# Moving the last two blocks' second-norm transposes and gate work into the start of the expert phase, with batch 1's choice rounds rescheduled

A Trainium2 kernel in raw Bass, reviewed for correctness before it was run.

## The reference

~~~python
import numpy as np
import jax
import jax.numpy as jnp
def _softmax(x, axis=-1):
    return jax.nn.softmax(x, axis=axis)
def _gelu(x):
    return jax.nn.gelu(x, approximate=True)
def _silu(x):
    return jax.nn.silu(x)
def _sigmoid(x):
    return jax.nn.sigmoid(x)
def _layernorm(x, axis=-1, eps=1e-05):
    m = jnp.mean(x, axis=axis, keepdims=True)
    v = jnp.var(x, axis=axis, keepdims=True)
    return (x - m) / jnp.sqrt(v + eps)
def _scatter_add(tgt, idx, src, axis=0):
    return tgt.at[idx].add(src)
def _segment_sum(src, seg, n):
    return jax.ops.segment_sum(src, seg, n)
kernel_name = 'mk_xattn_ffn_d1_seqx_r2_a49de9'
def setup_inputs(seed: int=0):
    np.random.seed(seed)
    _w = jnp.asarray
    def _rec_inputs():
        import jax
        import jax.numpy as jnp
        _rk = jax.random.key(seed)
        x = -0.0002928 + 1 * jax.random.normal(jax.random.fold_in(_rk, 1), (2, 2048, 512), jnp.float32)
        _lenS = 2048 - jax.random.randint(jax.random.fold_in(_rk, 7), (2,), 0, max(1, 2048 // 4) + 1, jnp.int32)
        _lenS2 = 77 - jax.random.randint(jax.random.fold_in(_rk, 8), (2,), 0, max(1, 77 // 4) + 1, jnp.int32)
        _ctx_768P = jax.random.normal(jax.random.fold_in(_rk, 11), (2, 16, 384), jnp.float32)
        _ctx_768c = jax.random.dirichlet(jax.random.fold_in(_rk, 511), 0.3 * jnp.ones((16,), jnp.float32), (2, 77))
        _ctx_768t = jnp.einsum('bsk,bkd->bsd', _ctx_768c, _ctx_768P)
        _ctx_768t = _ctx_768t * jax.lax.rsqrt(jnp.mean(jnp.square(_ctx_768t)) + 1e-12) * 0.953939
        ctx_768 = 2.09791e-05 + 1.00001 * (_ctx_768t + 0.3 * jax.random.normal(jax.random.fold_in(_rk, 611), (2, 77, 384), jnp.float32))
        return (x, ctx_768)
    x, ctx_768 = _rec_inputs()
    def _L0_xattn_setup():
        import jax, jax.numpy as jnp
        import numpy as np
        H = 8
        D = 64
        SCALE = D ** (-0.5)
        key = jax.random.key(seed)
        ks = jax.random.split(key, 7)
        B, Nq, Nkv = (2, 1024, 1024)
        Cq, Ck, I = (512, 384, H * D)
        return {'x': jax.random.normal(ks[0], (B, Nq, Cq), jnp.float32), 'context': jax.random.normal(ks[1], (B, Nkv, Ck), jnp.float32), 'Wq': jax.random.normal(ks[2], (Cq, I), jnp.float32) * Cq ** (-0.5), 'Wk': jax.random.normal(ks[3], (Ck, I), jnp.float32) * Ck ** (-0.5), 'Wv': jax.random.normal(ks[4], (Ck, I), jnp.float32) * Ck ** (-0.5), 'Wo': jax.random.normal(ks[5], (I, Cq), jnp.float32) * I ** (-0.5), 'bo': jnp.zeros((Cq,), jnp.float32)}
    _L0_xattn_all = _L0_xattn_setup()
    _L0_xattn_in = {k: v for k, v in _L0_xattn_all.items() if k in ('Wq', 'Wk', 'Wv', 'Wo', 'bo')}
    del _L0_xattn_all
    def _L0_ffn_setup():
        import jax, jax.numpy as jnp
        import numpy as np
        NUM_EXPERTS = 8
        EXPERT_CAPACITY = 2.0
        DIM = 512
        HIDDEN_DIM = 2048
        key = jax.random.key(seed)
        k_x, k_g, k_w1, k_w2 = jax.random.split(key, 4)
        n, t, d, f, e = (8, 512, DIM, HIDDEN_DIM, NUM_EXPERTS)
        x = jax.random.normal(k_x, (n, t, d), dtype=jnp.float32)
        gate_w = jax.random.normal(k_g, (e, d), dtype=jnp.float32) * 0.02
        w1 = jax.random.normal(k_w1, (e, d, f), dtype=jnp.float32) * 0.02
        w2 = jax.random.normal(k_w2, (e, f, d), dtype=jnp.float32) * 0.02
        return {'x': x, 'gate_w': gate_w, 'w1': w1, 'w2': w2}
    _L0_ffn_all = _L0_ffn_setup()
    _L0_ffn_in = {k: v for k, v in _L0_ffn_all.items() if k in ('gate_w', 'w1', 'w2')}
    del _L0_ffn_all
    return {'x': x, 'ctx_768': ctx_768, 'L0_xattn_Wq': _L0_xattn_in['Wq'], 'L0_xattn_Wk': _L0_xattn_in['Wk'], 'L0_xattn_Wv': _L0_xattn_in['Wv'], 'L0_xattn_Wo': _L0_xattn_in['Wo'], 'L0_xattn_bo': _L0_xattn_in['bo'], 'L0_ffn_gate_w': _L0_ffn_in['gate_w'], 'L0_ffn_w1': _L0_ffn_in['w1'], 'L0_ffn_w2': _L0_ffn_in['w2']}
def reference(x, ctx_768, L0_xattn_Wq, L0_xattn_Wk, L0_xattn_Wv, L0_xattn_Wo, L0_xattn_bo, L0_ffn_gate_w, L0_ffn_w1, L0_ffn_w2):
    import jax
    import jax.numpy as jnp
    def _L0_xattn_ref(x, context, Wq, Wk, Wv, Wo, bo):
        import jax, jax.numpy as jnp
        import numpy as np
        H = 8
        D = 64
        SCALE = D ** (-0.5)
        B, Nq, _ = x.shape
        Nkv = context.shape[1]
        q = (x @ Wq).reshape(B, Nq, H, D)
        k = (context @ Wk).reshape(B, Nkv, H, D)
        v = (context @ Wv).reshape(B, Nkv, H, D)
        sim = jnp.einsum('bihd,bjhd->bhij', q, k) * SCALE
        attn = jax.nn.softmax(sim, axis=-1)
        out = jnp.einsum('bhij,bjhd->bihd', attn, v).reshape(B, Nq, H * D)
        return out @ Wo + bo
    def _L0_ffn_ref(x, gate_w, w1, w2):
        import jax, jax.numpy as jnp
        import numpy as np
        NUM_EXPERTS = 8
        EXPERT_CAPACITY = 2.0
        DIM = 512
        HIDDEN_DIM = 2048
        n, t, d = x.shape
        e = gate_w.shape[0]
        k = int(EXPERT_CAPACITY * t / e)
        scores = jnp.einsum('ntd,ed->nte', x, gate_w)
        probs = jax.nn.softmax(scores, axis=-1)
        g, m = jax.lax.top_k(probs.transpose(0, 2, 1), k)
        batch_idx = jnp.arange(n)[:, None, None]
        xin = x[batch_idx, m]
        h = jnp.einsum('nekd,edf->nekf', xin, w1)
        h = jax.nn.gelu(h, approximate=False)
        h = jnp.einsum('nekf,efd->nekd', h, w2)
        out_tok = g[..., None] * h
        out = jnp.zeros((n, t, d), dtype=x.dtype).at[batch_idx, m].add(out_tok)
        return out
    x = x + _L0_xattn_ref(_layernorm(x, axis=-1), ctx_768, L0_xattn_Wq, L0_xattn_Wk, L0_xattn_Wv, L0_xattn_Wo, L0_xattn_bo)
    x = x + _L0_ffn_ref(_layernorm(x, axis=-1), L0_ffn_gate_w, L0_ffn_w1, L0_ffn_w2)
    return x
_drawn_inputs = setup_inputs
def setup_inputs(seed=0):
    import zlib
    import numpy as np
    out = dict(_drawn_inputs(seed))
    spreads = {'L0_xattn_bo': (0.0, 0.1)}
    factors = {}
    for name, (base, spread) in spreads.items():
        noise = np.random.default_rng([zlib.crc32(name.encode()), seed]).standard_normal(out[name].shape)
        drawn = base * np.exp(spread * noise) if base else spread * noise
        out[name] = jnp.asarray(drawn.astype(out[name].dtype))
    for name, factor in factors.items():
        out[name] = (out[name] * factor).astype(out[name].dtype)
    return out
~~~

## The kernel before

This version passed the check below.

Parts that the change does not touch are left out, as marked.

~~~python
import concourse.bass as bass
from concourse import mybir
from concourse.alu_op_type import AluOpType as ALU
from contextlib import ExitStack
F32 = mybir.dt.float32
F32R = mybir.dt.float32r
BF16 = mybir.dt.bfloat16
U32 = mybir.dt.uint32
ACT = mybir.ActivationFunctionType
AX = mybir.AxisListType
P = 128
B, S, D = 2, 2048, 512
H, HD = 8, 64
J, CK = 77, 384
E, F = 8, 2048
CAP = 2 * S // E
KD, KC, KF = D // P, CK // P, F // P
HJ = H * J
HALF = HJ // 2
MAIN, REST = 6 * J, 2 * J
PAIR = 2 * J
CH = [(c * P, min(P, HJ - c * P)) for c in range(-(-HJ // P))]
NCH = len(CH)
WC = NCH * P
TPB = 2
NT = S // P
NBLK = B * NT // TPB
COLS = B * E
CT = CAP // P
EPS = 1e-5
CAND = 3
ROUNDS = 15
NV = 5
def xattn_expert_choice(nc, x, ctx, wq, wk, wv, wo, bo, gate_w, w1, w2, out):
    xn2_rows = nc.dram_tensor("xn2_rows", (B * S, D), F32, kind="Internal").ap()
# ... lines 36 to 40 left out
    with top:
        def sb(scope, name, shape, dt=F32):
            return scope.enter_context(nc.sbuf_tensor(name, shape, dt))
        def sem(name):
            return top.enter_context(nc.semaphore(name))
# ... lines 46 to 60 left out
        XB = sb(top, "XB", [P, 2, TPB, D])
        XN = sb(top, "XN", [P, TPB, D])
# ... lines 63 to 71 left out
        ps = top.enter_context(nc.psum_tensor("ps", [P, 8, 512], F32))
# ... lines 73 to 99 left out
        G, GF = 4, KF // 4
# ... lines 101 to 105 left out
        AH = sb(attn, "AH", [P, B, KD, HJ], F32R)
        AL = sb(attn, "AL", [P, B, KD, HJ], F32R)
        BH = sb(attn, "BH", [P, B, NCH, D], F32R)
        BL = sb(attn, "BL", [P, B, NCH, D], F32R)
# ... lines 110 to 123 left out
        CONSTS = 9
# ... lines 125 to 148 left out
        d_x1 = [sem(f"d_x1{i}") for i in range(2)]
        d_xn2 = [sem(f"d_xn2{i}") for i in range(2)]
        (v_st1, v_mv1, g_ve1, g_rs1, g_nb1, a_xn, p_xT, a_xTh, v_xTl, p_s, v_max, v_nmax, a_exp, v_rec, g_prob,
         p_pT, a_tails, v_tails, a_pTh, v_pTl, p_o, g_xr, v_x1, v_st2, v_mv2, g_ve2, g_rs2, g_nb2, a_xn2, p_xn2T,
         a_xn2T, p_g, v_gmax, v_gsub, a_gexp, v_gsum, v_grec, v_gate) = (sem(n) for n in (
             "v_st1 v_mv1 g_ve1 g_rs1 g_nb1 a_xn p_xT a_xTh v_xTl p_s v_max v_nmax a_exp v_rec g_prob "
             "p_pT a_tails v_tails a_pTh v_pTl p_o g_xr v_x1 v_st2 v_mv2 g_ve2 g_rs2 g_nb2 a_xn2 p_xn2T a_xn2T p_g "
             "v_gmax v_gsub a_gexp v_gsum v_grec v_gate").split())
        def sp_setup(sp):
# ... lines 158 to 191 left out
        def pe_setup(pe):
# ... lines 193 to 228 left out
            for n, (kind, b, c) in enumerate(folds):
# ... lines 230 to 236 left out
                else:
                    lo, hi = c * P, (c + 1) * P
                    ts = [t for t in range(KD) if t * PAIR < hi and (t + 1) * PAIR > lo]
                    for t in ts:
                        last = nc.tensor.matmul(ps[:, 2 * (n % 4), :], vx[:, b, t, lo:hi], wo_sb[:, t, :],
                                                start=(t == ts[0]), stop=(t == ts[-1]))
                last.then_inc(p_fold, 1)
        def act_setup(act):
            act_normalise(act, XB[:, 0], rs1, nb1, XN, g_nb1, a_xn, 0)
            act_xTh(act, 0)
            for n in range(len(folds)):
# ... lines 248 to 250 left out
        def dve_setup(dve):
# ... lines 252 to 262 left out
            for m, (dst, step, bank) in enumerate(((kx, 0, 2), (vx, PAIR, 4))):
# ... lines 264 to 266 left out
                for t in range(KD):
                    for h in range(2):
                        at = step * t + h * J
                        last = nc.vector.tensor_copy(
                            dst[h * HD:(h + 1) * HD, :, t, at:at + J],
                            ps[h * HD:(h + 1) * HD, bank + t // 2,
                               (t % 2) * B * J:(t % 2 + 1) * B * J].rearrange("p (b j) -> p b j", b=B))
# ... lines 274 to 286 left out
        XR = sb(tiles, "XR", [P, 2, TPB, D])
        PR = sb(tiles, "PR", [P, TPB, H, J])
        pTh = sb(tiles, "pTh", [P, TPB, NCH, P], F32R)
        pTl = sb(tiles, "pTl", [P, TPB, NCH, P], F32R)
        X1 = sb(tiles, "X1", [P, 2, TPB, D])
        XN2 = sb(tiles, "XN2", [P, 2, TPB, D])
        xn2T = sb(tiles, "xn2T", [P, TPB, D])
        st2 = sb(tiles, "st2", [P, TPB, 6])
        mv2 = sb(tiles, "mv2", [P, TPB, 2])
        rs2 = sb(tiles, "rs2", [P, TPB])
        ve2 = sb(tiles, "ve2", [P, TPB])
        nb2 = sb(tiles, "nb2", [P, TPB])
        nmax = sb(tiles, "nmax", [P, TPB, H])
        smax = sb(tiles, "smax", [P, TPB, H])
# ... lines 301 to 307 left out
        FIRST, LAST = -1, NBLK
        LOOP = (4, NBLK // B + 2)
# ... lines 310 to 317 left out
        def transposed(i, has):
            return has(i + 1) and not at(i, -1)
        def tile_scores(t):
            return ps[:, 2 * t:2 * t + 2, 0:HALF].rearrange("p s (h j) -> p s h j", j=J)
        TAIL = CH[-1][1]
        tails = ps[0:TAIL, 1:3, HALF:HALF + P]
        gate_sc = ps[:, 3, HALF:HALF + TPB * E].rearrange("p (t e) -> p t e", e=E)
        gate_sc7 = ps[:, 7, 0:TPB * E].rearrange("p (t e) -> p t e", e=E)
        (s_init, s_bits, s_cand, s_hit, s_cnt, s_tot, s_kept, s_best, s_thr, s_link, s_mask, s_before, s_placed, s_vals, h_hot,
         h_used, h_found, h_fsum, h_idx) = (sem(n) for n in (
             "s_init s_bits s_cand s_hit s_cnt s_tot s_kept s_best s_thr s_link s_mask s_before s_placed s_vals h_hot "
             "h_used h_found h_fsum h_idx").split())
        SLOTS = 3
        GATED = NBLK // B + 2
        CHOICE = GATED + ROUNDS // SLOTS
        def at(i, n):
            return isinstance(i, int) and i == n
        def round_at(i, slot):
            if not isinstance(i, int):
                return None
            k = (i - GATED) * SLOTS + slot - (SLOTS - 1)
            return k if 0 <= k < ROUNDS else None
        def choice(bank):
            inside, sums = ps[:, bank, 128:128 + E * NT], ps[:, bank, 256:256 + E * NT]
            return inside, sums, ps[:, bank, 384:384 + E * CAND], ps[:, bank, 416:416 + NV * CT]
        BANK = (0, 7)
# ... lines 344 to 356 left out
        def dve_narrow(dve, b, k):
            n = b * ROUNDS + k + 1
            counts = choice(round_bank(b, k))[2].rearrange("p (e m) -> p e m", m=CAND)
            dve.wait_ge(s_tot, n)
# ... lines 361 to 366 left out
        def dve_round(dve, b, k):
            n = b * ROUNDS + k + 1
            if k == 0:
                dve.wait_ge(v_gate, (b + 1) * (NBLK // B))
# ... lines 371 to 392 left out
        def pe_round(pe, b, k):
            pe.wait_ge(s_cnt, b * ROUNDS + k + 1)
            nc.tensor.matmul(choice(round_bank(b, k))[2], ones_bf[:], cnt[:], start=True, stop=True).then_inc(s_tot, 1)
        def dve_masks(dve, b):
            dve_narrow(dve, b, ROUNDS - 1)
            dve.wait_ge(s_thr, (b + 1) * ROUNDS)
            nc.vector.tensor_tensor(tied[:], probs[:, b], spread(thr), ALU.is_equal)
            link(nc.vector.tensor_tensor(above[:], probs[:, b], spread(thr), ALU.is_gt))
# ... lines 401 to 503 left out
        def sp_attention(sp):
            def step(i, u, half, has):
# ... lines 506 to 512 left out
                for kind, n in lanes:
# ... lines 514 to 525 left out
                    else:
                        to1, to2, done = out_blk[n], xn2_blk[n], sp.snap(n + 1)
                        sp.wait_ge(v_x1, done)
                        sp.dma_start(to1, X1[:, u]).then_inc(d_x1[u], 16)
                        sp.wait_ge(a_xn2, done)
                        sp.dma_start(to2, XN2[:, u]).then_inc(d_xn2[u], 16)
            def has_(has, n):
                return has(n) if isinstance(n, int) else True
# ... lines 534 to 548 left out
        def pool_rstd(pool, mv, ve, rs, nb, ready, mid, scaled, done, used, n):
            pool.wait_ge(ready, n + 1)
            if not isinstance(n, int) or n > 0:
                pool.wait_ge(used, n)
            pool.tensor_tensor(nb[:], mv[:, :, 0], minus_c[:], ALU.mult)
# ... lines 554 to 558 left out
        def pool_gather(pool, i, first):
            if not first:
                passed(pool, f_rows, i * CT * 16)
            pool.wait_ge(h_idx, i + 1)
            pool.tensor_copy(gidx[:], flat_idx[:, bass.ds(i * CT, CT)]).then_inc(f_gidx, 1)
            passed(pool, f_gidx, i + 1)
            if first:
                pool.wait_ge(a_xn, NBLK)
                for u in range(2):
                    pool.wait_ge(d_xn2[u], 16 * NBLK // B // 2)
            else:
                passed(pool, f_tr, i * KD)
# ... lines 571 to 575 left out
        def pool_attention(pool):
            def step(i, u, half, has):
                if has(i - 1):
                    if at(i, 1):
                        pool.wait_ge(d_bo, 16 * TPB)
                    pool.wait_ge(d_xr[1 - u], 16 * half + 16 * u)
                    pool.tensor_tensor(XR[:, 1 - u], XR[:, 1 - u], bo_rows[:], ALU.add).then_inc(g_xr, 1)
                if at(i, NBLK):
                    pool_gather(pool, 0, True)
                if has(i - 2):
                    pool_rstd(pool, mv2, ve2, rs2, nb2, v_mv2, g_ve2, g_rs2, g_nb2, a_xn2, i - 2)
                if has(i + 2):
                    pool_rstd(pool, mv1, ve1, rs1, nb1, v_mv1, g_ve1, g_rs1, g_nb1, a_xn, i + 2)
# ... lines 589 to 594 left out
        def act_gate_exp(act, n):
            act.wait_ge(v_gsub, n + 1)
            nc.scalar.activation(gexp[:], gsub[:], ACT.Exp).then_inc(a_gexp, 1)
        def act_xn2T(act, n):
            act.wait_ge(p_xn2T, n + 1)
            nc.scalar.activation(xn2T[:], ps[:, 6:8, :], ACT.Copy).then_inc(a_xn2T, 1)
        def act_normalise(act, src, rs, nb, dst, ready, done, n):
            act.wait_ge(ready, n + 1)
            for t in range(TPB):
# ... lines 604 to 609 left out
        def act_attention(act):
# ... lines 611 to 615 left out
                                                accum_out=ssum[:, t * H + h:t * H + h + 1])
                last.then_inc(a_exp, 1)
            def step(i, u, half, has):
                if has(i - 1):
                    act.wait_ge(p_pT, i)
                    nc.scalar.activation(pTh[0:TAIL, :, NCH - 1, :], tails, ACT.Copy).then_inc(a_tails, 1)
                    nc.scalar.activation(pTh[:, :, 0:NCH - 1, :],
                                         ps[:, 6:8, :].rearrange("p t (c q) -> p t c q", q=P),
                                         ACT.Copy).then_inc(a_pTh, 1)
                if has(i - 3):
                    act_gate_exp(act, i - 3)
                if has(i):
                    exp(i, 0)
                if transposed(i, has):
                    act_xTh(act, i + 1)
                if has(i - 2):
                    if not isinstance(i, int) or i >= 4:
                        act.wait_ge(d_xn2[u], 16 * half - 16)
                    act_normalise(act, X1[:, u], rs2, nb2, XN2[:, u], g_nb2, a_xn2, i - 2)
                if has(i):
                    exp(i, 1)
                if has(i + 2):
                    act_normalise(act, XB[:, u], rs1, nb1, XN, g_nb1, a_xn, i + 2)
                if has(i - 2):
                    act_xn2T(act, i - 2)
            steps(act, step)
        def stats(src, st, done):
            for t in range(TPB):
                last = nc.vector.bn_stats(st[:, t, :], src[:, t, :])
            last.then_inc(done, 1)
        def aggregate(st, mv, done):
            for t in range(TPB):
                last = nc.vector.bn_aggr(mv[:, t, :], st[:, t, :])
            last.then_inc(done, 1)
        def dve_gate_scores(dve, n, scores):
            dve.wait_ge(p_g, n + 1)
            nc.vector.tensor_reduce(gmax[:], scores, AX.X, ALU.max).then_inc(v_gmax, 1)
            dve.wait_ge(v_gmax, n + 1)
            nc.vector.tensor_tensor(gsub[:], scores, gmax[:].unsqueeze(2).broadcast_to([P, TPB, E]),
                                    ALU.subtract).then_inc(v_gsub, 1)
        def dve_gate(dve, n):
            dve.wait_ge(a_gexp, n + 1)
            nc.vector.tensor_reduce(gsum[:], gexp[:], AX.X, ALU.add).then_inc(v_gsum, 1)
            dve.wait_ge(v_gsum, n + 1)
            nc.vector.reciprocal(grec[:], gsum[:]).then_inc(v_grec, 1)
            dve.wait_ge(v_grec, n + 1)
            b, pair = n // (NBLK // B), n % (NBLK // B) if isinstance(n, int) else n & (NBLK // B - 1)
# ... lines 663 to 668 left out
        def dve_x1(dve, n, u, stored):
            dve.wait_ge(p_o, n + 1)
            dve.wait_ge(g_xr, n + 1)
            if stored is not None:
                dve.wait_ge(d_x1[u], stored)
            nc.vector.tensor_tensor(X1[:, u], ps[:, 4:6, :], XR[:, u], ALU.add).then_inc(v_x1, 1)
        def dve_xTl(dve, n):
            dve.wait_ge(a_xTh, n + 1)
            nc.vector.tensor_tensor(xTl[:], ps[:, 6:8, :], xTh[:].bitcast(F32), ALU.subtract).then_inc(v_xTl, 1)
        def dve_attention(dve):
# ... lines 679 to 685 left out
            def step(i, u, half, has):
                if round_at(i, 0) is not None:
                    dve_round(dve, 0, round_at(i, 0))
                if at(i, CHOICE + 1):
                    dve_places(dve, 0, 1)
                    dve_rows(dve, 0)
                if has(i - 1):
# ... lines 693 to 697 left out
                    nc.vector.tensor_tensor(pTl[:, :, 0:NCH - 1, :],
                                            ps[:, 6:8, :].rearrange("p t (c q) -> p t c q", q=P),
                                            pTh[:, :, 0:NCH - 1, :].bitcast(F32), ALU.subtract).then_inc(v_pTl, 1)
                if round_at(i, 1) is not None:
                    dve_round(dve, 0, round_at(i, 1))
                if has(i - 3) and not at(i, CHOICE + 1):
                    dve_gate_scores(dve, i - 3, gate_sc)
                if has(i - 2):
                    dve_x1(dve, i - 2, u, 16 * half - 16 if not isinstance(i, int) or i >= 4 else None)
                if at(i, CHOICE + 1):
                    dve_vals(0, 0, 1)
                    dve_one_hot(0)
                    dve_found(dve, 0, BANK[0])
                    dve_gate_scores(dve, i - 3, gate_sc)
                if has(i):
                    maximum(i, 0)
                if has(i - 2):
                    dve.wait_ge(v_x1, i - 1)
                    stats(X1[:, u], st2, v_st2)
                if has(i + 2):
                    dve.wait_ge(d_x[u], 16 * half + 32)
# ... lines 719 to 727 left out
                if has(i + 2):
                    dve.wait_ge(v_st1, i + 3)
                if at(i, CHOICE):
                    dve.wait_ge(p_s, 2 * i + 2)
                    dve_masks(dve, 0)
# ... lines 733 to 736 left out
                if has(i - 3):
                    dve_gate(dve, i - 3)
                if transposed(i, has):
                    dve_xTl(dve, i + 1)
                if has(i):
                    for t in range(TPB):
                        dve.wait_ge(a_exp, 2 * i + t + 1)
                        nc.vector.reciprocal(srec[:, t * H:(t + 1) * H],
                                             ssum[:, t * H:(t + 1) * H]).then_inc(v_rec, 1)
                if round_at(i, 2) is not None:
                    dve_round(dve, 0, round_at(i, 2))
                if at(i, GATED + 1):
                    dve_gate_parts(0)
                if at(i, CHOICE):
                    dve_chosen(dve, 0)
            steps(dve, step)
            dve_x1(dve, NBLK - 1, (NBLK - 1) % 2, 16 * (NBLK // 2 - 1))
            dve.wait_ge(v_x1, NBLK)
            stats(X1[:, (NBLK - 1) % 2], st2, v_st2)
            dve.wait_ge(g_nb2, NBLK - 1)
            dve.wait_ge(v_st2, NBLK)
            aggregate(st2, mv2, v_mv2)
        def pe_xT():
# ... lines 760 to 763 left out
            last.then_inc(p_xT, 1)
        def pe_gate(scores):
            for t in range(TPB):
                for dk in range(KD):
                    last = nc.tensor.matmul(scores[:, t, :], xn2T[:, t, dk * P:(dk + 1) * P], gwT[:, dk, :],
                                            start=(dk == 0), stop=(dk == KD - 1))
            last.then_inc(p_g, 1)
        def pe_xn2T(u):
            for t in range(TPB):
                for dk in range(KD):
                    last = nc.tensor.transpose(ps[:, 6 + t, dk * P:(dk + 1) * P],
                                               XN2[:, u, t, dk * P:(dk + 1) * P], ident[:])
            last.then_inc(p_xn2T, 1)
        def pe_attention(pe):
            def three(psum, pairs, **kw):
# ... lines 779 to 783 left out
                return last
            def second_norm(i, u, has):
                pe.wait_ge(a_xn2, i - 1)
                if has(i + 1):
                    pe.wait_ge(v_xTl, i + 2)
                pe_xn2T(u)
            def step(i, u, half, has):
                if round_at(i - 1, 2) is not None:
                    pe_round(pe, 0, round_at(i - 1, 2))
                if at(i, CHOICE + 1):
                    pe_before(pe, 0, 1)
                if has(i - 1):
                    pe.wait_ge(g_prob, 2 * i - 1)
                    if has(i - 3):
                        pe.wait_ge(a_xn2T, i - 2)
                    elif has(i):
                        pe.wait_ge(v_xTl, i + 1)
# ... lines 801 to 808 left out
                if has(i - 3):
                    pe.wait_ge(a_xn2T, i - 2)
                    pe_gate(gate_sc)
                if round_at(i, 0) is not None:
                    pe_round(pe, 0, round_at(i, 0))
                if at(i, 0):
                    pe.wait_ge(e_lo, len(folds))
                if has(i):
# ... lines 817 to 824 left out
                    for t in range(TPB):
                        for part in range(2):
                            if has(i - 1) and (t, part) == (0, 1):
                                pe.wait_ge(v_tails, i)
                            if has(i - 3) and (t, part) == (1, 1):
                                pe.wait_ge(v_gsub, i - 2)
                            if round_at(i, 1) is not None and (t, part) == (1, 1):
                                pe_round(pe, 0, round_at(i, 1))
                            last = three(ps[:, 2 * t + part, 0:HALF],
# ... lines 834 to 843 left out
                if has(i - 1):
# ... lines 845 to 848 left out
                    if isinstance(n, int):
                        batch = n // (NBLK // B)
                        base = [(batch * NCH + c) * D for c in range(NCH)]
                    else:
                        base0 = pe.snap(n // (NBLK // B) * (NCH * D))
                        base = [base0 + c * D for c in range(NCH)]
                    fh, fl = (m[:].rearrange("p b k n -> p (b k n)") for m in (BH, BL))
                    for t in range(TPB):
                        last = three(ps[:, 4 + t, :],
                                     [(pTh[0:k, t, c, :], pTl[0:k, t, c, :],
                                       fh[0:k, bass.ds(base[c], D)], fl[0:k, bass.ds(base[c], D)])
                                      for c, (_, k) in enumerate(CH)])
                        if t == 0 and has(i - 2) and not at(i, NBLK):
                            second_norm(i, u, has)
                        if t == 0 and at(i, CHOICE):
                            pe.wait_ge(a_exp, 2 * i + 1)
                            pe_before(pe, 0, 0)
                        if t == 0 and at(i, CHOICE + 1):
                            pe.wait_ge(s_vals, 1)
                            pe_lookup(pe, 0, BANK[0])
                    last.then_inc(p_o, 1)
                elif has(i - 2):
                    second_norm(i, u, has)
                if at(i, CHOICE + 1):
                    second_norm(i, u, has)
            steps(pe, step)
        tiles.close()
        attn.close()
        ffn = ExitStack()
        SLOTS1, SLOTS2 = 4, 8
        w1h = sb(ffn, "w1h", [P, SLOTS1, KD, P], F32R)
        w1l = sb(ffn, "w1l", [P, SLOTS1, KD, P], F32R)
        w2h = sb(ffn, "w2h", [P, SLOTS2, D], F32R)
        w2l = sb(ffn, "w2l", [P, SLOTS2, D], F32R)
        eTh = sb(ffn, "eTh", [P, 2, KD, CAP], F32R)
        eTl = sb(ffn, "eTl", [P, 2, KD, CAP], F32R)
        hf = sb(ffn, "hf", [P, 2, CAP])
        hh = sb(ffn, "hh", [P, 4, CAP], F32R)
        hl = sb(ffn, "hl", [P, 4, CAP], F32R)
        Y = sb(ffn, "Y", [P, CT, D])
        flat_eTh = eTh[:].rearrange("p b k n -> p (b k n)")
        flat_eTl = eTl[:].rearrange("p b k n -> p (b k n)")
        EB = KD * CAP
        def columns(eng, body):
            body(0, True)
            body(1, True)
            with eng.Fori(2, COLS - 1, 1) as i:
                body(i, True)
            body(COLS - 1, False)
        ROUNDS_AT = range(2, 2 + ROUNDS)
        CHOICE_AT = ROUNDS_AT[-1] + 1
        LOOKUP = 3
        TURNS = tuple(range(KF // 2, KF, 2))
        def sp_experts(sp):
            for g in range(2, G):
                sp_weights(sp, 0, 0, g, True)
            with sp.Fori(1, COLS, 1) as i:
                for g in range(G):
                    sp_weights(sp, i, i & (E - 1), g, True)
        def pool_experts(pool):
            def body(i, more):
                if more:
                    pool_gather(pool, i + 1, False)
                pool.tensor_copy(sidx[:], flat_idx[:, bass.ds(i * CT, CT)]).then_inc(f_sidx, 1)
                passed(pool, f_sidx, i + 1)
                for c in range(CT):
                    if c < CT // 2:
                        passed(pool, f_yd, i * (CT // 2) + c + 1)
                    else:
                        passed(pool, f_ya, i * (CT // 2) + c - CT // 2 + 1)
                    pool.indirect_dma_start(out=out_rows,
                                            out_offset=bass.IndirectOffsetOnAxis(ap=sidx[:, c:c + 1], axis=0),
                                            in_=Y[:, c, :], in_offset=None, compute_op=ALU.add,
                                            ).then_inc(f_scat, 16)
                passed(pool, f_scat, (i + 1) * CT * 16)
                pool.sem_inc(f_yfree, 1)
            pool_rstd(pool, mv2, ve2, rs2, nb2, v_mv2, g_ve2, g_rs2, g_nb2, a_xn2, NBLK - 1)
            for u in range(2):
                pool.wait_ge(d_xn2[u], 16 * NBLK // 2)
                pool.wait_ge(d_x1[u], 16 * NBLK // 2)
            columns(pool, body)
        def act_experts(act):
            def weights(i, f, wait1, wait2):
                g, j = divmod(f, GF)
                if j == 0:
                    act.wait_ge(f_raw[g % 2], 64 * i + 32 * (g // 2 + 1))
                if wait1 is not None:
                    act.wait_ge(f_up, wait1)
                nc.scalar.activation(w1h[:, f % SLOTS1], w1_raw[:, g % 2, :, j * P:(j + 1) * P],
                                     ACT.Copy).then_inc(f_w1h, 1)
                if wait2 is not None:
                    act.wait_ge(f_down, wait2)
                nc.scalar.activation(w2h[:, f % SLOTS2], w2_raw[:, g % 2, j, :], ACT.Copy).then_inc(f_w2h, 1)
            def token_chunk(i, k, bank):
                act.wait_ge(f_tr, i * KD + k + 1)
                half = (i & 1) * EB
                nc.scalar.activation(flat_eTh[:, bass.ds(half + k * CAP, CAP)], ps[:, bank, :],
                                     ACT.Copy).then_inc(f_eTh, 1)
            def body(i, more):
                for f in range(KF):
                    if f + 2 < KF:
                        weights(i, f + 2, i * KF + f - 1 if f >= 2 else None,
                                i * KF + f - 5 if f >= 6 else None)
                    elif more:
                        weights(i + 1, f + 2 - KF, i * KF + f - 1, i * KF + f - 5)
                    act.wait_ge(f_up, i * KF + f + 1)
                    if f >= 2:
                        act.wait_ge(f_h, i * KF + f - 1)
                    nc.scalar.activation(hf[:, f % 2, :], ps[:, 4 + f % 2, :], ACT.Gelu).then_inc(f_gelu, 1)
                    if at(i, 0) and f == 0:
                        act_gate_exp(act, NBLK - 2)
                        act_xn2T(act, NBLK - 1)
                    if at(i, 0) and f == 2:
                        act_gate_exp(act, NBLK - 1)
                    if more and f - 1 in TURNS:
                        token_chunk(i + 1, TURNS.index(f - 1), 6)
                act.wait_ge(f_yfree, i + 1)
                for c in range(CT // 2, CT):
                    if c < CT - 1:
                        act.wait_ge(f_out, i * (CT - 1) + c + 1)
                    else:
                        act.wait_ge(f_down, (i + 1) * KF)
                    nc.scalar.activation(Y[:, c, :], ps[:, c, :], ACT.Copy,
                                         scale=flat_gate[:, bass.ds(i * CT + c, 1)]).then_inc(f_ya, 1)
            act.wait_ge(p_o, NBLK)
            for f in range(2):
                weights(0, f, None, None)
            for k in range(KD):
                token_chunk(0, k, k)
            u = (NBLK - 1) % 2
            act.wait_ge(d_xn2[u], 16 * (NBLK // 2 - 1))
            act_normalise(act, X1[:, u], rs2, nb2, XN2[:, u], g_nb2, a_xn2, NBLK - 1)
            columns(act, body)
        def dve_experts(dve):
            def weights(f, n):
                g, j = divmod(f, GF)
                dve.wait_ge(f_w1h, n + 1)
                nc.vector.tensor_tensor(w1l[:, f % SLOTS1], w1_raw[:, g % 2, :, j * P:(j + 1) * P],
                                        w1h[:, f % SLOTS1].bitcast(F32), ALU.subtract).then_inc(f_w1l, 1)
                dve.wait_ge(f_w2h, n + 1)
                nc.vector.tensor_tensor(w2l[:, f % SLOTS2], w2_raw[:, g % 2, j, :],
                                        w2h[:, f % SLOTS2].bitcast(F32), ALU.subtract).then_inc(f_w2l, 1)
            def token_chunk(i, k, bank):
                dve.wait_ge(f_eTh, i * KD + k + 1)
                at = bass.ds((i & 1) * EB + k * CAP, CAP)
                nc.vector.tensor_tensor(flat_eTl[:, at], ps[:, bank, :], flat_eTh[:, at].bitcast(F32),
                                        ALU.subtract).then_inc(f_eTl, 1)
            def body(i, more):
                for f in range(KF):
                    if f + 2 < KF or more:
                        weights((f + 2) % KF, i * KF + f + 2)
                    dve.wait_ge(f_gelu, i * KF + f + 1)
                    if f >= 4:
                        dve.wait_ge(f_down, i * KF + f - 3)
                    nc.vector.tensor_copy(hh[:, f % 4], hf[:, f % 2, :]).then_inc(f_hh, 1)
                    dve.wait_ge(f_hh, i * KF + f + 1)
                    nc.vector.tensor_tensor(hl[:, f % 4], hf[:, f % 2, :], hh[:, f % 4].bitcast(F32),
                                            ALU.subtract).then_inc(f_h, 1)
                    if more and f == LOOKUP - 2:
                        dve_one_hot(i + 1)
                    if more and f == LOOKUP:
                        dve_found(dve, i + 1, BANK[1])
                    if at(i, 0) and f == 0:
                        dve_gate(dve, NBLK - 2)
                        dve_vals(0, 1, E)
                    if at(i, 0) and f == 1:
                        dve_gate_scores(dve, NBLK - 1, gate_sc7)
                    if at(i, 0) and f == 2:
                        dve_gate(dve, NBLK - 1)
                    q = i * KF + f if isinstance(i, int) else None
                    if q in ROUNDS_AT:
                        dve_round(dve, 1, q - ROUNDS_AT[0])
                    if q == CHOICE_AT:
                        dve_masks(dve, 1)
                    if q == CHOICE_AT + 2:
                        dve_chosen(dve, 1)
                    if q == CHOICE_AT + 4:
                        dve_places(dve, 1, 1)
                        dve_rows(dve, 1)
                    if q == CHOICE_AT + 5:
                        dve_gate_parts(1)
                    if q == CHOICE_AT + 6:
                        dve_vals(1, 0, E)
                    if more and f - 1 in TURNS:
                        token_chunk(i + 1, TURNS.index(f - 1), 6)
                dve.wait_ge(f_yfree, i + 1)
                for c in range(CT // 2):
                    dve.wait_ge(f_out, i * (CT - 1) + c + 1)
                    nc.vector.tensor_scalar(Y[:, c, :], ps[:, c, :], flat_gate[:, bass.ds(i * CT + c, 1)],
                                            None, ALU.mult).then_inc(f_yd, 1)
            dve.sem_inc(f_yfree, 1)
            for f in range(2):
                weights(f, f)
            for k in range(KD):
                token_chunk(0, k, k)
            dve_gate_scores(dve, NBLK - 2, gate_sc7)
            columns(dve, body)
        def pe_experts(pe):
            def transposes(i, k, bank):
                if k == 0:
                    pe.wait_ge(f_rows, 16 * CT * (i + 1))
                if bank == 6:
                    pe.wait_ge(f_eTl, i * KD + k)
                for c in range(CT):
                    last = nc.tensor.transpose(ps[:, bank, c * P:(c + 1) * P],
                                               rows_in[:, c, k * P:(k + 1) * P], ident[:])
                last.then_inc(f_tr, 1)
            def up(i, f):
                pe.wait_ge(f_w1l, i * KF + f + 1)
                if f == 0:
                    pe.wait_ge(f_eTl, (i + 1) * KD)
                if at(i, 0) and f == 0:
                    pe.wait_ge(v_x1, NBLK)
                if f >= 2:
                    pe.wait_ge(f_gelu, i * KF + f - 1)
                for k in range(KD):
                    chunk = bass.ds(halves[0] + k * CAP, CAP)
                    wh, wl = w1h[:, f % SLOTS1, k, :], w1l[:, f % SLOTS1, k, :]
                    nc.tensor.matmul(ps[:, 4 + f % 2, :], wh, flat_eTh[:, chunk], start=(k == 0), stop=False)
                    nc.tensor.matmul(ps[:, 4 + f % 2, :], wh, flat_eTl[:, chunk], start=False, stop=False)
                    last = nc.tensor.matmul(ps[:, 4 + f % 2, :], wl, flat_eTh[:, chunk], start=False,
                                            stop=(k == KD - 1))
                last.then_inc(f_up, 1)
            def down(i, f):
                pe.wait_ge(f_h, i * KF + f + 1)
                pe.wait_ge(f_w2l, i * KF + f + 1)
                for c in range(CT):
                    th, tl = (t[:, f % 4, c * P:(c + 1) * P] for t in (hh, hl))
                    wh, wl = w2h[:, f % SLOTS2, :], w2l[:, f % SLOTS2, :]
                    nc.tensor.matmul(ps[:, c, :], th, wh, start=(f == 0), stop=False)
                    nc.tensor.matmul(ps[:, c, :], th, wl, start=False, stop=False)
                    last = nc.tensor.matmul(ps[:, c, :], tl, wh, start=False, stop=(f == KF - 1))
                    if f == KF - 1 and c < CT - 1:
                        last.then_inc(f_out, 1)
                last.then_inc(f_down, 1)
            halves = [0]
            def body(i, more):
                halves[0] = (i & 1) * EB if isinstance(i, int) else pe.snap((i & 1) * EB)
                for f in range(KF):
                    up(i, f)
                    q = i * KF + f if isinstance(i, int) else None
                    if at(i, 0) and f == 0:
                        pe.wait_ge(a_xn2, NBLK)
                        pe.wait_ge(v_gsub, NBLK - 1)
                        pe_xn2T((NBLK - 1) % 2)
                    if at(i, 0) and f == 1:
                        pe.wait_ge(a_xn2T, NBLK)
                        pe_gate(gate_sc7)
                    if q is not None and q - 1 in ROUNDS_AT:
                        pe_round(pe, 1, q - 1 - ROUNDS_AT[0])
                    if more and f == LOOKUP:
                        pe_lookup(pe, i + 1, BANK[1])
                    if q == CHOICE_AT + 1:
                        pe_before(pe, 1, 0)
                    if q == CHOICE_AT + 3:
                        pe_before(pe, 1, 1)
                    if f >= 2:
                        down(i, f - 2)
                    if more and f in TURNS:
                        transposes(i + 1, TURNS.index(f), 6)
                for f in range(KF - 2, KF):
                    down(i, f)
            pe.wait_ge(v_gsub, NBLK - 2)
            for k in range(KD):
                transposes(0, k, k)
            pe.wait_ge(a_xn2T, NBLK - 1)
            pe_gate(gate_sc7)
            columns(pe, body)
        with nc.Block() as block:
            @block.sync
            def _(sp):
                sp_setup(sp)
                sp_attention(sp)
                sp_experts(sp)
            @block.gpsimd
            def _(pool):
                pool_setup(pool)
                pool_attention(pool)
                pool_experts(pool)
            @block.scalar
            def _(act):
                act_setup(act)
                act_attention(act)
                act_experts(act)
            @block.vector
            def _(dve):
                dve_setup(dve)
                dve_attention(dve)
                dve_experts(dve)
            @block.tensor
# ... lines 1139 to 1143 left out
_INS = ['x', 'ctx_768', 'L0_xattn_Wq', 'L0_xattn_Wk', 'L0_xattn_Wv', 'L0_xattn_Wo', 'L0_xattn_bo', 'L0_ffn_gate_w',
        'L0_ffn_w1', 'L0_ffn_w2']
def kernel(**inputs):
# ... lines 1147 to 1152 left out
    for name in _INS:
        a = _np.ascontiguousarray(inputs[name])
        arrays[f"in_{name}_dram"] = a
        args.append(nc.dram_tensor(f"in_{name}_dram", a.shape, _mybir.dt.from_np(a.dtype), kind="ExternalInput").ap())
    out = nc.dram_tensor("out_dram", (B, S, D), _mybir.dt.float32, kind="ExternalOutput").ap()
# ... lines 1158 to 1161 left out
~~~

## The change

The end of attention left TensorE waiting for block 14's second layernorm before it could start the expert phase. The change issues the first expert's token transposes first. It then spreads the transposes, gate matmuls, gate softmax and last normalise of blocks 14 and 15 over the start of the expert phase and the first turns of expert column 0. Batch 1's threshold rounds start one turn later, and its mask, placement and value stages are re-spaced to fit.

~~~diff
--- before.py
+++ after.py
@@ -635,9 +635,9 @@
                 if has(i):
                     exp(i, 1)
                 if has(i + 2):
                     act_normalise(act, XB[:, u], rs1, nb1, XN, g_nb1, a_xn, i + 2)
-                if has(i - 2):
+                if has(i - 2) and not at(i, NBLK):
                     act_xn2T(act, i - 2)
             steps(act, step)
         def stats(src, st, done):
             for t in range(TPB):
@@ -868,10 +868,8 @@
                             pe_lookup(pe, 0, BANK[0])
                     last.then_inc(p_o, 1)
                 elif has(i - 2):
                     second_norm(i, u, has)
-                if at(i, CHOICE + 1):
-                    second_norm(i, u, has)
             steps(pe, step)
         tiles.close()
         attn.close()
         ffn = ExitStack()
@@ -894,9 +892,9 @@
             body(1, True)
             with eng.Fori(2, COLS - 1, 1) as i:
                 body(i, True)
             body(COLS - 1, False)
-        ROUNDS_AT = range(2, 2 + ROUNDS)
+        ROUNDS_AT = range(3, 3 + ROUNDS)
         CHOICE_AT = ROUNDS_AT[-1] + 1
         LOOKUP = 3
         TURNS = tuple(range(KF // 2, KF, 2))
         def sp_experts(sp):
@@ -955,11 +953,15 @@
                     if f >= 2:
                         act.wait_ge(f_h, i * KF + f - 1)
                     nc.scalar.activation(hf[:, f % 2, :], ps[:, 4 + f % 2, :], ACT.Gelu).then_inc(f_gelu, 1)
                     if at(i, 0) and f == 0:
+                        u = (NBLK - 1) % 2
+                        act.wait_ge(d_xn2[u], 16 * (NBLK // 2 - 1))
+                        act_normalise(act, X1[:, u], rs2, nb2, XN2[:, u], g_nb2, a_xn2, NBLK - 1)
+                    if at(i, 0) and f == 1:
                         act_gate_exp(act, NBLK - 2)
                         act_xn2T(act, NBLK - 1)
-                    if at(i, 0) and f == 2:
+                    if at(i, 0) and f == 3:
                         act_gate_exp(act, NBLK - 1)
                     if more and f - 1 in TURNS:
                         token_chunk(i + 1, TURNS.index(f - 1), 6)
                 act.wait_ge(f_yfree, i + 1)
@@ -974,11 +976,9 @@
             for f in range(2):
                 weights(0, f, None, None)
             for k in range(KD):
                 token_chunk(0, k, k)
-            u = (NBLK - 1) % 2
-            act.wait_ge(d_xn2[u], 16 * (NBLK // 2 - 1))
-            act_normalise(act, X1[:, u], rs2, nb2, XN2[:, u], g_nb2, a_xn2, NBLK - 1)
+            act_xn2T(act, NBLK - 2)
             columns(act, body)
         def dve_experts(dve):
             def weights(f, n):
                 g, j = divmod(f, GF)
@@ -1008,27 +1008,29 @@
                         dve_one_hot(i + 1)
                     if more and f == LOOKUP:
                         dve_found(dve, i + 1, BANK[1])
                     if at(i, 0) and f == 0:
-                        dve_gate(dve, NBLK - 2)
+                        dve_gate_scores(dve, NBLK - 2, gate_sc7)
                         dve_vals(0, 1, E)
                     if at(i, 0) and f == 1:
+                        dve_gate(dve, NBLK - 2)
+                    if at(i, 0) and f == 2:
                         dve_gate_scores(dve, NBLK - 1, gate_sc7)
-                    if at(i, 0) and f == 2:
+                    if at(i, 0) and f == 3:
                         dve_gate(dve, NBLK - 1)
                     q = i * KF + f if isinstance(i, int) else None
                     if q in ROUNDS_AT:
                         dve_round(dve, 1, q - ROUNDS_AT[0])
                     if q == CHOICE_AT:
                         dve_masks(dve, 1)
-                    if q == CHOICE_AT + 2:
+                    if q == CHOICE_AT + 3:
                         dve_chosen(dve, 1)
-                    if q == CHOICE_AT + 4:
+                    if q == CHOICE_AT + 5:
                         dve_places(dve, 1, 1)
                         dve_rows(dve, 1)
-                    if q == CHOICE_AT + 5:
+                    if q == CHOICE_AT + 7:
                         dve_gate_parts(1)
-                    if q == CHOICE_AT + 6:
+                    if q == CHOICE_AT + 8:
                         dve_vals(1, 0, E)
                     if more and f - 1 in TURNS:
                         token_chunk(i + 1, TURNS.index(f - 1), 6)
                 dve.wait_ge(f_yfree, i + 1)
@@ -1040,9 +1042,8 @@
             for f in range(2):
                 weights(f, f)
             for k in range(KD):
                 token_chunk(0, k, k)
-            dve_gate_scores(dve, NBLK - 2, gate_sc7)
             columns(dve, body)
         def pe_experts(pe):
             def transposes(i, k, bank):
                 if k == 0:
@@ -1086,22 +1087,22 @@
                 halves[0] = (i & 1) * EB if isinstance(i, int) else pe.snap((i & 1) * EB)
                 for f in range(KF):
                     up(i, f)
                     q = i * KF + f if isinstance(i, int) else None
-                    if at(i, 0) and f == 0:
+                    if at(i, 0) and f in (0, 2):
+                        pe.wait_ge(a_xn2T, NBLK - 1 + f // 2)
+                        pe_gate(gate_sc7)
+                    if at(i, 0) and f == 1:
                         pe.wait_ge(a_xn2, NBLK)
                         pe.wait_ge(v_gsub, NBLK - 1)
                         pe_xn2T((NBLK - 1) % 2)
-                    if at(i, 0) and f == 1:
-                        pe.wait_ge(a_xn2T, NBLK)
-                        pe_gate(gate_sc7)
                     if q is not None and q - 1 in ROUNDS_AT:
                         pe_round(pe, 1, q - 1 - ROUNDS_AT[0])
                     if more and f == LOOKUP:
                         pe_lookup(pe, i + 1, BANK[1])
-                    if q == CHOICE_AT + 1:
+                    if q == CHOICE_AT + 2:
                         pe_before(pe, 1, 0)
-                    if q == CHOICE_AT + 3:
+                    if q == CHOICE_AT + 4:
                         pe_before(pe, 1, 1)
                     if f >= 2:
                         down(i, f - 2)
                     if more and f in TURNS:
@@ -1110,10 +1111,10 @@
                     down(i, f)
             pe.wait_ge(v_gsub, NBLK - 2)
             for k in range(KD):
                 transposes(0, k, k)
-            pe.wait_ge(a_xn2T, NBLK - 1)
-            pe_gate(gate_sc7)
+            pe.wait_ge(a_xn2, NBLK - 1)
+            pe_xn2T((NBLK - 2) % 2)
             columns(pe, body)
         with nc.Block() as block:
             @block.sync
             def _(sp):
~~~

## The check

The check is the build for the chip, then a run in the instruction-level simulator with its race detector on. The run must end, and the outputs must be finite and agree with the reference within bounds. The ways it can end:

A. it passes
B. a data race: two accesses to the same memory (SBUF, PSUM or DRAM) that nothing orders, a PSUM bank conflict among them
C. a semaphore race: a wait that different increments can meet, or an increment or clear that is not ordered with a wait and can change what the wait sees
D. deadlock or hang: instructions wait on each other for ever, whether the build finds the cycle, the simulator stops, or the run times out
E. NaN or inf turns up in an output or on the way
F. wrong values: finite, but they differ from the reference by more than the check allows
G. a read of memory that was never written or still holds another tile's data, or an access out of bounds
H. the build refuses the kernel: no space, an operand or instruction that the hardware rules do not allow, or a check of the builder such as low-precision accumulation
I. the chip stops the program with an error

## The review, before the run

Constants: NBLK=16, KF=16, ROUNDS=15, CHOICE=15, LOOKUP=3. With q = i*KF+f, `ROUNDS_AT` is now 3..17 and `CHOICE_AT` is 18.

**Counts and deadlock.**
- `p_xn2T` reaches 14 in attention, 15 before `columns`, and 16 at PE f=1.
- `a_xn2T` reaches 15 from ACT's `act_xn2T(act, NBLK - 2)` and 16 at ACT f=1. PE waits for `NBLK - 1 + f // 2`, which is 15 and 16.
- `v_gsub` is 14 after step 16, 15 at DVE f=0 and 16 at DVE f=2. The consumers are PE f=1 (15) and ACT f=1 and f=3 (15, 16).
- ACT f=0 needs `g_nb2` 16. Pool supplies it before its columns, from `v_mv2` 16, which DVE sets before the expert phase.
- Each wait points to earlier work, so no cycle appears.

**SBUF reuse after `tiles.close()`.** X1, XN2 and xn2T are used past the close, as before.
- From the visible sizes, the FFN buffers end at about 110.6 KB and XN2 starts at or above 111.9 KB from the same base. X1 can meet only `Y`.
- `Y` is written at the end of column 0, after PE has waited for `a_xn2` 16. The later read of `X1[:, 1]` is therefore safe.

**gsub, gexp, xn2T.** `dve_gate(14)` waits for `a_gexp` 15 before `dve_gate_scores(15)` rewrites gsub. `act_xn2T(15)` waits for `p_xn2T` 16, which PE issues after block 14's gate. Both are safe.

**Banks 6 and 7, transposes and gates.** Block 15's probability-transpose readers finish before `pe_xn2T(14)`. Gate 14 waits for `a_xn2T` 15, `pe_xn2T(15)` waits for `v_gsub` 15, and gate 15 waits for `a_xn2T` 16. Bank 6's later transposes follow these.

**Bank 7, lookup of column 1: the least trusted place.** At PE f=3, `pe_lookup(pe, i + 1, BANK[1])` writes bank 7, columns 416..435.
- DVE now reads `gate_sc7` (bank 7, columns 0..15) in `dve_gate_scores(dve, NBLK - 1, gate_sc7)` at f=2.
- Before the change that read was at f=1, and PE f=3 ran `pe_round(1, 0)` ahead of the lookup. That round's `s_cnt` wait came from DVE f=2, after the scores, so it ordered the two.
- Now the first `pe_round` of batch 1 is at q=4, after the lookup.
- The latest waits that remain ahead of the lookup are `f_w1l` >= 4 (start of DVE f=1), `f_gelu` >= 2, `f_h` >= 1 and `a_xn2T` 16. There is presumably also `h_hot` 2, from `dve_one_hot(1)` at DVE f=1. None of these follows DVE's f=2 score reads.

The bytes are disjoint, but the bank and partitions are the same. The Trainium skill's PSUM page states that collisions go by bank and 32-partition quadrant, and that different columns do not help. The kernel follows that rule elsewhere: `pe.wait_ge(v_gsub, i - 2)` guards score columns 0..307 of bank 3 against the gate columns.

**Bank 7, around column 2.** The same loss recurs if batch 1's rounds use bank 7, as `BANK` suggests.
- `dve_masks(1)` reads the last counts at DVE q=18. `pe_lookup(2)` is at PE q=19, held by nothing later than DVE q=17, where its `h_hot` comes from. Formerly `pe_before(1, 0)` at q=18, which presumably waits for the masks, came first.
- `pe_before(1, 0)` at PE q=20 writes bank 7, while `dve_found(2)` reads it at DVE q=19. The visible waits reach only DVE q=18.

**Timing.** PE has about 24 wide matmuls between gate 15 and the lookup, so a real overlap in time is unlikely. A detector based on ordering would still report it. One that needs actual overlap or shared bytes would not. A wait inside the hidden `pe_lookup` could also close it.

**Numerics and build.** The same instructions run with the same operands, and no shape or dtype changes. Lookup values for experts 1..7 are still made at DVE f=0, before `dve_one_hot(1)`.

Chances: A 0.28, B 0.61, C 0.02, D 0.03, E 0.01, F 0.02, G 0.01, H 0.01, I 0.01.

Forecast: B

## The result

The version failed with a data race.

~~~text
PsumBankConflict: PSUM bank conflict (core 0): DVE READ(ps) and the earlier PE WRITE(ps) both use PSUM bank 7, partitions 0-31, and nothing orders them: the earlier instruction is PE instruction #2009 and engine DVE is only synchronized with PE instructions through #1978. Two engines may not access one 2048-byte PSUM bank within the same 32-partition quadrant at the same time, reads included and whether or not their bytes overlap (here partitions 0-127 on PE and 0-127 on DVE): the bank is one single-ported RAM per partition and the hardware does not arbitrate. On trn2 the NEFF runs to completion and NRT reports TRAINIUM_NC_ERROR_TYPE_PSUM_COLLISION (NRT_EXEC_COMPLETED_WITH_ERR, code 1004), a colliding read can return corrupted data and a colliding Activation or DVE write is mostly dropped; measured for every pairing of a PE write, an Activation read or write and a DVE read or write in one block, clean across quadrants and across banks. Order the two with a semaphore wait, or put them on different banks. (neuron-cc's scheduler fences such pairs, in a pass concourse does not run; Tile serializes the accesses to each PSUM bank.)
Prior Instruction I-5831 :  PE Matmult out=[dt.float32@ps_set+4000:[[4096, 128], [1, 20]]] in=[dt.bfloat16@vals_set+440:[[5120, 128], [1, 20]], dt.bfloat16@hot_set+768:[[2048, 128], [1, 128]]] start_tensor_calc=False stop_tensor_calc=False tile_size=(128, 128) tile_position=(0, 0) 
Current Instruction I-2866 : DVE TensorReduce wait:S[p_g]>=16 out=[dt.float32@gmax_set:[[2, 128], [1, 2]]] in=[dt.float32@ps_set+3584:[[4096, 128], [8, 2], [1, 8]]] op=AluOpType.max axis=AxisListType.X  update:S[v_gmax]++1
~~~

## The repair

A later version passed the same check. Against the failing version:

~~~diff
--- before.py
+++ after.py
@@ -1091,21 +1091,26 @@
                     if at(i, 0) and f in (0, 2):
                         pe.wait_ge(a_xn2T, NBLK - 1 + f // 2)
                         pe_gate(gate_sc7)
                     if at(i, 0) and f == 1:
                         pe.wait_ge(a_xn2, NBLK)
                         pe.wait_ge(v_gsub, NBLK - 1)
                         pe_xn2T((NBLK - 1) % 2)
                     if q is not None and q - 1 in ROUNDS_AT:
                         pe_round(pe, 1, q - 1 - ROUNDS_AT[0])
+                    if at(i, 0) and f == LOOKUP:
+                        pe.wait_ge(v_gsub, NBLK)
+                    if at(i, 1) and f == LOOKUP:
+                        pe.wait_ge(s_mask, 3)
                     if more and f == LOOKUP:
                         pe_lookup(pe, i + 1, BANK[1])
                     if q == CHOICE_AT + 2:
+                        pe.wait_ge(h_found, 3)
                         pe_before(pe, 1, 0)
                     if q == CHOICE_AT + 4:
                         pe_before(pe, 1, 1)
                     if f >= 2:
                         down(i, f - 2)
                     if more and f in TURNS:
                         transposes(i + 1, TURNS.index(f), 6)
                 for f in range(KF - 2, KF):
                     down(i, f)
~~~

## Which parts matter

Each of these was run through the same check:

- only the part of the repair at lines 1100 to 1100 (from `if more and f == LOOKUP:`) of the failing version: failed with a data race ("PsumBankConflict: PSUM bank conflict (core 0): PE WRITE(ps) and the earlier DVE READ(ps) both use PSUM bank 7, partitions 0-31, and nothing orders them: the earlier instruction is DVE instruction #791 and engine PE is only synchronized with DVE instructions through #786. Two engines may not access one 2048-byte PSUM bank within the same 32-partition quadrant at the same time, reads included and whether or not their bytes overlap (here partitions 0-127 on DVE and 0-127 on PE): the bank is one single-ported RAM per partition and the hardware does not arbit")
- only the part of the repair at lines 1103 to 1103 (from `pe_before(pe, 1, 0)`) of the failing version: failed with a data race, as before

## Why

**The fault.** Two lines that the change moved relative to each other both use PSUM bank 7, and nothing orders them. DVE at column 0, f=2 runs `dve_gate_scores(dve, NBLK - 1, gate_sc7)`, which reads bank 7, columns 0..15. PE at column 0, f=3 runs `pe_lookup(pe, i + 1, BANK[1])`, which writes bank 7, columns 416..435.

The tool's operands name this pair. `ps_set+3584` is 7 × 512, the start of bank 7, and the DVE instruction waits for `p_g` >= 16, so it is block 15's max reduction. `ps_set+4000` is 3584 + 416, with 20 = NV × CT columns, so it is the lookup's output.

The instruction numbers fit as well. Suppose #1978 is the last gate matmul of block 15 and waits are not numbered. `down(0, 0)` then adds 12 matmuls and `up(0, 3)` adds 12, so the lookup begins at #2003. Instruction #2009 is its seventh, which agrees with `hot_set+768` = 6 × 128.

**Why the old version was ordered.** DVE read block 15's scores at f=1 and ran `dve_round(1, 0)` at f=2. PE at f=3 ran `pe_round` before the lookup. Its wait `pe.wait_ge(s_cnt, b * ROUNDS + k + 1)` for 16 needed the count that `dve_round(1, 0)` makes at DVE f=2, hence came after the score reads. That wait was the fence, although it was written for the count.

The change delays both: the scores go to DVE f=2, and `ROUNDS_AT = range(3, 3 + ROUNDS)` puts the first `pe_round` at q=4, after the lookup. The remaining visible waits reach DVE's f=1 at most (`f_w1l` >= 4). The one-hot at `LOOKUP - 2` is also at DVE f=1; the wait for it would be in lines left out. `p_g` orders the read after the gate matmul, but not against the later lookup.

**The repair.** `pe.wait_ge(v_gsub, NBLK)` before the lookup removes the reported conflict. `v_gsub` reaches 16 on the subtraction, which is the second and last read of those scores and follows the max reduction. The gate matmuls it depends on are issued earlier, at PE f=2, and the full repair ran to its end. This is real ordering and not a way to quiet the check.

`pe.wait_ge(h_found, 3)` before `pe_before(pe, 1, 0)` is also needed. With only the waits before the lookup, the check still failed on bank 7, now as a PE write after a DVE read (#791 against #786). The full repair, which adds only this line, passed.

By the schedule, the pair is probably `dve_found` for column 2 at DVE q=19 and `pe_before(1, 0)`, which moved from PE q=18 to q=20. Column 2 would bring `h_found` to 3 if each call adds one. The printed excerpt does not name the two instructions. With only the `h_found` line the check failed with a data race as before.

`pe.wait_ge(s_mask, 3)` guards the lookup of column 2 at PE q=19. Batch 1's masks are now at DVE q=18, and `pe_before(1, 0)` no longer precedes that lookup. The wait was run only together with the `v_gsub` wait, so no run shows that it is needed by itself. Its increments and `round_bank` are in lines left out.

The moved transposes, the normalise and the gate-exp calls appear in no message, and the repair leaves them untouched.

**Not settled.** The evidence does not show whether the two accesses overlapped in simulated time, only that nothing ordered them and that the lookup matmul came first.

## On a chip

It can do harm on a chip: the Trainium skill's page "PSUM — Partial Sum Buffer" says a TensorE write and a VectorE read of one bank and quadrant at the same time raise `PSUM_COLLISION` (status 1004) and mostly return wrong data to the reader, even at disjoint columns. DVE's reads of block 15's gate scores could then return wrong data. Whether the two really overlap on silicon depends on timing that no run shows.

## The review in hindsight

The review was right, and it named the pair that the tool reported. The deciding step was to ask what had ordered the old read and write. It found that `pe_round(1, 0)` at PE f=3 had done so through `s_cnt`, and that the first `pe_round` now comes "at q=4, after the lookup". It then listed the latest remaining visible waits and a presumed one on `h_hot`, and found that none of these reaches DVE's score reads at f=2.

It also foresaw the conflict between `pe_before(1, 0)` and `dve_found(2)`, which fits the partial run. Its other place, the masks against the lookup of column 2, got a wait in the repair but was not separated by a run.

One step was weak: "PE has about 24 wide matmuls between gate 15 and the lookup, so a real overlap in time is unlikely." The count was right, but only PE's side was weighed. Before its score read, DVE must pass the one-hot and `dve_gate(dve, NBLK - 2)` at f=1. At f=2 it has two weight subtractions, the wait for `f_gelu` and the split of `hf`. In the simulator the lookup's matmul came before the read, so the 24 matmuls did not keep the two in the supposed order.

## What to carry to other kernels

When stages are moved to other turns of a loop, list for each PSUM bank which wait ordered each neighbouring pair of engine accesses before. Then check that the wait, and the increment that meets it, still lie between them; it may belong to an unrelated stage, as `s_cnt` did here. Count by bank and 32-partition quadrant, since disjoint columns do not help. After the first such pair, look for others made by the same shift: here the two waits before the lookup were not enough, and a second conflict in the same bank appeared.
